# A change to a kernel

A Trainium2 kernel in Tile. Each change is traced through the code before it is run; then its result is given, and at the end why.

## The inputs

The reference program's inputs, by name, type and shape:

~~~text
x: float32 [1, 2048, 256]
ctx_2048: float32 [1, 1601, 512]
mask_S_fk1: float32 [2048]
mask_S_fk0: float32 [2048]
L0_xattn_Wq: float32 [256, 1024]
L0_xattn_Wk: float32 [512, 1024]
L0_xattn_Wv: float32 [512, 1024]
L0_xattn_Wo: float32 [1024, 256]
L0_xattn_bo: float32 [256]
L0_xattn_token_indices_A: int32 [2]
L0_xattn_token_indices_B: int32 [2]
L1_xattn_wq: float32 [256, 256]
L1_xattn_wk: float32 [512, 64]
L1_xattn_wv: float32 [512, 64]
L1_xattn_wo: float32 [256, 256]
L1_xattn_norm_w: float32 [256]
L2_xattn_Wq: float32 [256, 1024]
L2_xattn_Wk: float32 [512, 1024]
L2_xattn_Wv: float32 [512, 1024]
L2_xattn_Wo: float32 [1024, 256]
L2_xattn_bo: float32 [256]
L2_xattn_token_indices_A: int32 [2]
L2_xattn_token_indices_B: int32 [2]
L3_xattn_Wq: float32 [256, 1024]
L3_xattn_Wk: float32 [512, 1024]
L3_xattn_Wv: float32 [512, 1024]
L3_xattn_Wo: float32 [1024, 256]
L3_xattn_bo: float32 [256]
L3_xattn_token_indices_A: int32 [2]
L3_xattn_token_indices_B: int32 [2]
~~~

## The kernel

This version passes the check below.

~~~python
from collections import deque, namedtuple
from contextlib import ExitStack
import concourse.bass as bass
import concourse.tile as tile
from concourse import mybir
from concourse.bass import ts
from concourse.masks import make_identity
from concourse._compat import with_exitstack
FP = mybir.dt.float32
BF = mybir.dt.bfloat16
I32 = mybir.dt.int32
AF = mybir.ActivationFunctionType
ALU = mybir.AluOpType
AX = mybir.AxisListType
PSUM = bass.MemoryType.PSUM
P = 128
QB = 512
SUPPRESS = 20.0
EPS = 1e-5
Piece = namedtuple("Piece", "run cost shared", defaults=(True,))
def spans(total, step):
    return [(a, min(step, total - a)) for a in range(0, total, step)]
@with_exitstack
def tile_cross_attention_stack(ctx: ExitStack, tc: tile.TileContext, t: dict, out: bass.AP):
    nc = tc.nc
    x, cond = t["x"], t["ctx_2048"]
    _, S, C = x.shape
    _, T, CT = cond.shape
    NQ = S // P
    NC = C // P
    NCT = CT // P
    NB = S // QB
    QT = QB // P
    TCH = spans(T, P)
    NT = len(TCH)
    TBK = spans(T, 512)
    NK = len(TBK)
    TAIL, NTAIL = TBK[-1]
    masked_names = ["L0_xattn_", "L2_xattn_", "L3_xattn_"]
    NP = 22
    LAST_ADDED = 6
    const = ctx.enter_context(tc.tile_pool(name="const", bufs=1))
    weights = ctx.enter_context(tc.tile_pool(name="weights", bufs=2))
    heads = ctx.enter_context(tc.tile_pool(name="heads", bufs=2))
    probs = ctx.enter_context(tc.tile_pool(name="probs", bufs=NP))
    work = ctx.enter_context(tc.tile_pool(name="work", bufs=2))
    small = ctx.enter_context(tc.tile_pool(name="small", bufs=2))
    dram = ctx.enter_context(tc.tile_pool(name="dram", bufs=1, space=bass.MemoryType.DRAM))
    ps_o = ctx.enter_context(tc.tile_pool(name="ps_o", bufs=1, space=PSUM))
    ps_m = ctx.enter_context(tc.tile_pool(name="ps_m", bufs=1, space=PSUM))
    scores_pools = ctx.enter_context(ExitStack())
    ident = const.tile([P, P], FP, name="ident")
    make_identity(nc, ident)
    ones = const.tile([P, P], FP, name="ones")
    nc.vector.memset(ones, 1.0)
    class Scores:
        turn = 0
        def by_pairs(self):
            scores_pools.close()
            self.pairs = scores_pools.enter_context(tc.tile_pool(name="ps_s", bufs=2, space=PSUM))
            self.third = scores_pools.enter_context(tc.tile_pool(name="ps_b", bufs=1, space=PSUM))
            self.banks = None
        def singly(self):
            scores_pools.close()
            self.pairs = self.third = None
            self.banks = scores_pools.enter_context(tc.tile_pool(name="ps_t", bufs=6, space=PSUM))
        def pair(self, shape=(2, QB)):
            return self.pairs.tile([P, *shape], FP, name="s")
        def b(self):
            return self.third.tile([P, 2, QB], FP, name="b")
        def heads(self, three):
            if self.banks:
                return [self.banks.tile([P, 1, QB], FP, name="t") for _ in range(2)]
            self.turn += 1
            return [self.b() if three and self.turn % 3 == 0 else self.pair()]
    psum = Scores()
    psum.by_pairs()
    xs = const.tile([P, NB, NC, QB], FP, name="xs")
    xT_dram = [dram.tile([NB, P, NC, QB], FP, name=f"xT{l}") for l in range(4)]
    ctxT_dram = dram.tile([P, NCT, T], FP, name="ctxT")
    NL = len(masked_names)
    NTOK = 4 * NL
    def token_numbers():
        idx = const.tile([P, NTOK], I32, name="tok_idx")
        for l, name in enumerate(masked_names):
            for s, which, queue in ((0, "A", nc.sync), (2, "B", nc.scalar)):
                queue.dma_start(
                    out=idx[:, 4 * l + s : 4 * l + s + 2],
                    in_=t[name + "token_indices_" + which]
                    .rearrange("(o s) -> o s", o=1).to_broadcast((P, 2)),
                )
        tok = const.tile([P, NTOK], FP, name="tok")
        nc.vector.tensor_copy(tok, idx)
        wrap = small.tile([P, NTOK], FP, name="wrap", bufs=1)
        nc.vector.tensor_scalar(wrap, tok, 0.0, float(T), ALU.is_lt, ALU.mult)
        nc.vector.tensor_tensor(tok, tok, wrap, ALU.add)
        return tok
    def key_order(tok):
        N = NT + NTAIL
        pos = probs.tile([P, N], FP, name="p")
        nc.gpsimd.iota(
            pos[:, :NT], pattern=[[P, NT]], base=0, channel_multiplier=1,
            allow_small_or_imprecise_dtypes=True,
        )
        nc.gpsimd.iota(
            pos[:, NT:], pattern=[[1, NTAIL]], base=TAIL, channel_multiplier=0,
            allow_small_or_imprecise_dtypes=True,
        )
        square = [P, NTOK, NTOK]
        def across(v):
            return v.rearrange("p (j o) -> p j o", o=1).to_broadcast(square)
        def along(v):
            return v.rearrange("p (o i) -> p o i", o=1).to_broadcast(square)
        before = probs.tile(square, FP, name="p")
        nc.gpsimd.memset(before, 1.0)
        nc.gpsimd.affine_select(
            before, before, pattern=[[1, NTOK], [-1, NTOK]], compare_op=ALU.is_gt, fill=0.0,
            base=0, channel_multiplier=0,
        )
        pair = probs.tile(square, FP, name="p")
        first = const.tile([P, NTOK], FP, name="first")
        keep = small.tile([P, NTOK], FP, name="keep", bufs=1)
        nc.vector.tensor_tensor(pair, across(tok), along(tok), ALU.is_equal)
        nc.vector.tensor_tensor(pair, pair, before, ALU.mult)
        nc.vector.tensor_reduce(first, pair, AX.X, ALU.max)
        nc.vector.tensor_scalar(first, first, 0.0, None, ALU.is_equal)
        nc.vector.scalar_tensor_tensor(first, tok, 0.0, first, ALU.is_ge, ALU.mult)
        nc.vector.scalar_tensor_tensor(first, tok, float(T), first, ALU.is_lt, ALU.mult)
        rank = const.tile([P, NTOK], FP, name="rank")
        nc.vector.tensor_tensor(pair, along(tok), across(tok), ALU.is_lt)
        nc.vector.tensor_tensor(pair, pair, along(first), ALU.mult)
        nc.vector.tensor_reduce(rank, pair, AX.X, ALU.add)
        count = small.tile([P, 1], FP, name="count", bufs=1)
        nc.vector.tensor_reduce(count, first, AX.X, ALU.add)
        where = small.tile([P, NTOK], FP, name="where", bufs=1)
        nc.vector.tensor_tensor(where, tok, rank, ALU.subtract)
        nc.vector.tensor_tensor(where, where, first, ALU.mult)
        nc.vector.tensor_scalar(keep, first, -4.0 * T, 4.0 * T, ALU.mult, ALU.add)
        nc.vector.tensor_tensor(where, where, keep, ALU.add)
        mine = small.tile([P, NTOK], FP, name="mine", bufs=1)
        nc.vector.tensor_tensor(mine, tok, first, ALU.mult)
        src = const.tile([P, N], FP, name="src")
        def sources(a, b):
            n = b - a
            wide = [P, n, NTOK]
            def tokens_of(v):
                return v.rearrange("p (o j) -> p o j", o=1).to_broadcast(wide)
            def at_positions(v):
                return v.rearrange("p (n o) -> p n o", o=1).to_broadcast(wide)
            test = probs.tile(wide, FP, name="p")
            spec = probs.tile([P, n], FP, name="p")
            place = probs.tile([P, n], FP, name="p")
            to, at = src[:, a:b], pos[:, a:b]
            nc.vector.tensor_tensor(test, at_positions(at), tokens_of(where), ALU.is_ge)
            nc.vector.tensor_reduce(to, test, AX.X, ALU.add)
            nc.vector.tensor_tensor(to, to, at, ALU.add)
            nc.vector.tensor_scalar(place, at, count, float(T), ALU.add, ALU.subtract)
            nc.vector.scalar_tensor_tensor(to, place, 0.0, to, ALU.is_lt, ALU.mult)
            nc.vector.tensor_tensor(test, at_positions(place), tokens_of(rank), ALU.is_equal)
            nc.vector.tensor_tensor(test, test, tokens_of(mine), ALU.mult)
            nc.vector.tensor_reduce(spec, test, AX.X, ALU.add)
            nc.vector.tensor_tensor(to, to, spec, ALU.add)
        rows = const.tile([P, NT], I32, name="src_rows")
        sources(0, NT)
        nc.vector.tensor_copy(rows, src[:, :NT])
        return rows, src[:, NT:], lambda: sources(NT, N)
    def width(c):
        return sum(m for _, m in TCH[c : c + 2])
    def context_slice(c, held):
        a = TCH[c][0]
        n = width(c)
        ct = work.tile([P, NCT, 2 * P], FP, name="ct", bufs=3)
        nc.sync.dma_start(out=ct[:, :, :n], in_=ctxT_dram[:, :, a : a + n])
        held[c] = lambda k: ct[:, k, :n]
    def gather(c):
        rows = probs.tile([P, 2, CT], FP, name="p")
        for d, (_, m) in enumerate(TCH[c : c + 2]):
            nc.gpsimd.indirect_dma_start(
                out=rows[:m, d, :], out_offset=None, in_=cond[0],
                in_offset=bass.IndirectOffsetOnAxis(ap=src_rows[:m, c + d : c + d + 1], axis=0),
            )
        return rows
    def first_context_slice(c, rows):
        ct = work.tile([P, NCT, 2 * P], FP, name="ct", bufs=3)
        pt = psum.b().rearrange("p d (k j) -> p d k j", j=P)
        chunks = TCH[c : c + 2]
        for d, (_, m) in enumerate(chunks):
            for k in range(NCT):
                nc.tensor.transpose(pt[:, d, k, :m], rows[:m, d, ts(k, P)], ident[:m, :m])
        a, n, m = TCH[c][0], width(c), chunks[0][1]
        nc.scalar.copy(
            ct[:, :, :n].rearrange("p k (d j) -> p d k j", j=m), pt[:, : len(chunks), :, :m]
        )
        nc.sync.dma_start(out=ctxT_dram[:, :, a : a + n], in_=ct[:, :, :n])
        return lambda k: ct[:, k, :n]
    RA, RB, RE = 0, 3, 6
    HALVES = (0, 64)
    tail_keys = [const.tile([P, NTAIL], BF, name=f"tail_keys{l}") for l in range(NL)]
    bias_rows = const.tile([P, S], BF, name="bias_rows")
    def three_parts(src, shape, put):
        rest = src
        for i in range(2):
            part = small.tile([P, *shape], BF, name=f"part{i}")
            nc.vector.tensor_copy(part, rest)
            nc.vector.tensor_copy(put(i), part)
            less = small.tile([P, *shape], FP, name=f"less{i}")
            nc.vector.tensor_tensor(less, rest, part, ALU.subtract)
            rest = less
        nc.vector.tensor_copy(put(2), rest)
    def masks_parts():
        masks = probs.tile([P, 2, NQ], FP, name="p")
        with nc.allow_non_contiguous_dma(reason="2048 values of a mask, once"):
            nc.sync.dma_start(out=masks[:, 0, :], in_=t["mask_S_fk1"].rearrange("(n p) -> p n", p=P))
            nc.sync.dma_start(out=masks[:, 1, :], in_=t["mask_S_fk0"].rearrange("(n p) -> p n", p=P))
        parts = const.tile([P, 6, NQ], FP, name="mask_parts")
        def make():
            nc.vector.tensor_scalar(masks, masks, -1.0, 1.0, ALU.mult, ALU.add)
            nc.vector.tensor_scalar(masks, masks, -SUPPRESS, None, ALU.mult)
            for m in range(2):
                three_parts(masks[:, m, :], [NQ], lambda i: parts[:, 3 * m + i, :])
        return parts, make
    def bias_rows_of(b):
        bias_cols = probs.tile([P, QT, P], FP, name="p")
        nc.gpsimd.memset(bias_cols, 0.0)
        for h in HALVES:
            nc.gpsimd.tensor_copy(
                bias_cols[:, :, h + RA : h + RE],
                mask_parts[:, :, b * QT : (b + 1) * QT].rearrange("p r q -> p q r"),
            )
        def transposed():
            pt = ps_m.tile([P, QT, P], FP, name="pm")
            for q in range(QT):
                nc.tensor.transpose(pt[:, q, :], bias_cols[:, q, :], ident)
            nc.vector.tensor_copy(bias_rows[:, ts(b, QB)], pt.rearrange("p a b -> p (a b)"))
        return Piece(transposed, 0.5)
    row_of = const.tile([P, 2], FP, name="row_of")
    for j, (r0, r1) in enumerate(((RA, RB), (RB, RE))):
        for h in HALVES:
            nc.vector.tensor_reduce(
                row_of[h : h + 64, j : j + 1], ident[h : h + 64, h + r0 : h + r1], AX.X, ALU.add
            )
    def token_marks(l):
        marks = probs.tile([P, 2, NTAIL], FP, name="p")
        for to, j in ((0, 0), (1, 2)):
            nc.vector.tensor_scalar(
                marks[:, to, :], src_tail, tok[:, 4 * l + j : 4 * l + j + 1], None,
                ALU.is_equal,
            )
            nc.vector.scalar_tensor_tensor(
                marks[:, to, :], src_tail, tok[:, 4 * l + j + 1 : 4 * l + j + 2],
                marks[:, to, :], ALU.is_equal, ALU.max,
            )
        only = probs.tile([P, NTAIL], FP, name="p")
        nc.vector.tensor_tensor(only, marks[:, 0, :], marks[:, 1, :], ALU.is_gt)
        nc.vector.tensor_scalar(tail_keys[l], only, row_of[:, 0:1], None, ALU.mult)
        nc.vector.scalar_tensor_tensor(
            tail_keys[l], marks[:, 1, :], row_of[:, 1:2], tail_keys[l], ALU.mult, ALU.add
        )
    QUARTERS = (0, 32, 64, 96)
    bo_of = []
    normw = const.tile([P, NC], FP, name="normw")
    den_rows = const.tile([P, 4], FP, name="den_rows")
    one_row = const.tile([P, 1], FP, name="one_row")
    sel = const.tile([64, 4, 4, 32], FP, name="sel")
    def small_constants():
        with nc.allow_non_contiguous_dma(reason="columns of 256 values"):
            for name in masked_names:
                bo_of.append(const.tile([P, NC], FP, name="bo_" + name))
                nc.gpsimd.dma_start(out=bo_of[-1], in_=t[name + "bo"].rearrange("(k p) -> p k", p=P))
            nc.gpsimd.dma_start(out=normw, in_=t["L1_xattn_norm_w"].rearrange("(k p) -> p k", p=P))
        nc.gpsimd.memset(sel, 0.0)
        for h, r in enumerate(QUARTERS):
            nc.gpsimd.tensor_copy(den_rows[:, h : h + 1], ident[:, r + 16 : r + 17])
            nc.gpsimd.tensor_copy(
                sel[:, :, h, :16], ident[:64, :64].rearrange("p (g d) -> p g d", d=16)
            )
        nc.vector.tensor_reduce(one_row, den_rows, AX.X, ALU.add)
    factors = dram.tile([NB, P, QT], FP, name="factors")
    def two_values(v, wv, c, ct):
        f = wv.shape[2]
        chunks = TCH[c : c + 2]
        m = chunks[0][1]
        pv = ps_m.tile([P, QB // P, P], FP, name="pm")
        for d, (_, md) in enumerate(chunks):
            for k in range(NCT):
                nc.tensor.matmul(
                    pv[:md, d, :f], ct(k)[:, d * P : d * P + md], wv[:, k, :],
                    start=(k == 0), stop=(k == NCT - 1),
                )
        nc.scalar.copy(v[:m, c : c + len(chunks), :], pv[:m, : len(chunks), :f])
    class Block:
        pass
    class Masked:
        BLOCKS, HEADS = 8, 2
        SUBS = [(0, 1)]
        def __init__(self, l):
            self.l, self.name = l, masked_names[l]
        def load(self, n):
            u = Block()
            u.layer, u.n = self, n
            u.kT = u.v = None
            u.wq = weights.tile([P, NC, P], FP, name="wq")
            u.wk = weights.tile([P, NCT, P], FP, name="wk", bufs=1)
            u.wv = weights.tile([P, NCT, P], FP, name="wv", bufs=1)
            for to, w in ((u.wq, "Wq"), (u.wk, "Wk"), (u.wv, "Wv")):
                nc.sync.dma_start(
                    out=to,
                    in_=t[self.name + w][:, ts(n, P)].rearrange("(k p) f -> p k f", p=P),
                )
            return u
        def load_wo(self, u):
            u.wo = weights.tile([P, C], FP, name="wo")
            nc.sync.dma_start(out=u.wo, in_=t[self.name + "Wo"][ts(u.n, P), :])
        def projections(self, u):
            def keys(c, ct):
                if u.kT is None:
                    u.kT = heads.tile([P, T], FP, name="kT")
                a, n = TCH[c][0], width(c)
                pk = ps_m.tile([P, QB], FP, name="pm")[:, :n]
                for k in range(NCT):
                    nc.tensor.matmul(pk, u.wk[:, k, :], ct(k), start=(k == 0), stop=(k == NCT - 1))
                nc.scalar.copy(u.kT[:, a : a + n], pk)
            def values(c, ct):
                if u.v is None:
                    u.v = heads.tile([P, NT, P], FP, name="v")
                two_values(u.v, u.wv, c, ct)
            return keys, values
        def own_keys(self, u):
            return []
        def own_values(self, u):
            return []
        def query_pieces(self, unit):
            xt = unit.transposed_x()
            def queries():
                unit.q = heads.tile([P, QB], FP, name="q", bufs=3)
                pq = ps_m.tile([P, QB], FP, name="pm")
                for k in range(NC):
                    nc.tensor.matmul(
                        pq, unit.u.wq[:, k, :], xt[:, k, :], start=(k == 0), stop=(k == NC - 1)
                    )
                nc.scalar.mul(unit.q, pq, 64 ** -0.5)
            return [(11, Piece(queries, 2.0))]
    class Grouped:
        BLOCKS = 4
        SUBS = [(0, 1, 2, 3)]
        name = "L1_xattn_"
        ks = vs = None
        def load(self, n):
            u = Block()
            u.layer, u.n = self, n
            u.kT = u.v = None
            if n == 0:
                self.wk = weights.tile([P, NCT, 64], FP, name="wk", bufs=1)
                self.wv = weights.tile([P, NCT, 64], FP, name="wv", bufs=1)
                for to, w in ((self.wk, "wk"), (self.wv, "wv")):
                    nc.sync.dma_start(
                        out=to, in_=t[self.name + w].rearrange("(k p) f -> p k f", p=P)
                    )
            u.wq = weights.tile([P, NC, 4, 32], FP, name="wq")
            nc.gpsimd.memset(u.wq, 0.0)
            with nc.allow_non_contiguous_dma(reason="16 columns of a head at a time"):
                for k in range(NC):
                    nc.sync.dma_start(
                        out=u.wq[:, k, :, :16],
                        in_=t[self.name + "wq"][ts(k, P), ts(n, 64)].rearrange(
                            "p (h d) -> p h d", d=16
                        ),
                    )
            for k in range(NC):
                nc.gpsimd.tensor_scalar(
                    u.wq[:, k], u.wq[:, k], normw[:, k : k + 1], None, ALU.mult
                )
            return u
        def load_wo(self, u):
            u.wo = weights.tile([P, C], FP, name="wo")
            nc.gpsimd.memset(u.wo, 0.0)
            for h, r in enumerate(QUARTERS):
                nc.sync.dma_start(
                    out=u.wo[r : r + 16, :],
                    in_=t[self.name + "wo"][64 * u.n + 16 * h : 64 * u.n + 16 * h + 16, :],
                )
        def projections(self, u):
            if u.n:
                return None
            def keys(c, ct):
                if self.ks is None:
                    self.ks = heads.tile([64, T], FP, name="ks", bufs=1)
                a, n = TCH[c][0], width(c)
                pk = ps_m.tile([P, QB], FP, name="pm")[:64, :n]
                for k in range(NCT):
                    nc.tensor.matmul(
                        pk, self.wk[:, k, :], ct(k), start=(k == 0), stop=(k == NCT - 1)
                    )
                nc.scalar.copy(self.ks[:, a : a + n], pk)
            def values(c, ct):
                if self.vs is None:
                    self.vs = heads.tile([P, NT, 64], FP, name="vs", bufs=1)
                two_values(self.vs, self.wv, c, ct)
            return keys, values
        def own_keys(self, u):
            def spread(a, n):
                if u.kT is None:
                    u.kT = heads.tile([P, T], FP, name="kT")
                pk = ps_m.tile([P, QB], FP, name="pm")[:, :n]
                nc.tensor.matmul(
                    pk, sel[:, u.n].rearrange("p h d -> p (h d)"), self.ks[:, a : a + n],
                    start=True, stop=True,
                )
                nc.scalar.activation(u.kT[:, a : a + n], pk, AF.Identity, bias=one_row)
            return [Piece(lambda a=a, n=n: spread(a, n), n / 512) for a, n in TBK]
        def own_values(self, u):
            def spread():
                u.v = heads.tile([P, NT, 32], FP, name="v")
                nc.gpsimd.memset(u.v, 0.0)
                nc.gpsimd.memset(u.v[:, :, 16:17], 1.0)
                for c0, n, m in ((0, NT - 1, P), (NT - 1, 1, TCH[-1][1])):
                    nc.gpsimd.tensor_copy(
                        u.v[:m, c0 : c0 + n, :16], self.vs[:m, c0 : c0 + n, ts(u.n, 16)]
                    )
            return [Piece(spread, 0.0)]
        def query_pieces(self, unit):
            xt = unit.transposed_x()
            factor = work.tile([P, QB], FP, name="factor")
            src = factors[unit.b].rearrange("p q -> (p q)").rearrange("(o n) -> o n", o=1)
            nc.sync.dma_start(out=factor, in_=src.to_broadcast((P, QB)))
            def queries():
                unit.q = heads.tile([P, QB], FP, name="q", bufs=3)
                pq = ps_m.tile([P, QB], FP, name="pm")
                for k in range(NC):
                    nc.tensor.matmul(
                        pq, unit.u.wq[:, k].rearrange("p h d -> p (h d)"), xt[:, k, :],
                        start=(k == 0), stop=(k == NC - 1),
                    )
                nc.vector.tensor_tensor(unit.q, pq, factor, ALU.mult)
            return [(7, Piece(queries, 2.0))]
    layers = [Masked(0), Grouped(), Masked(1), Masked(2)]
    def first_x(b):
        pt = psum.pair()
        for k in range(NC):
            for q in range(QT):
                nc.tensor.transpose(pt[:, k, ts(q, P)], x_rows[b][:, q, ts(k, P)], ident)
        nc.scalar.copy(xs[:, b], pt)
    def keep(l, b):
        nc.sync.dma_start(out=xT_dram[l][b], in_=xs[:, b])
    def norm_factors(l, b):
        held = {}
        def squares():
            held["x"] = work.tile([P, NC, QB], FP, name="xT")
            nc.scalar.activation(held["x"], xs[:, b], AF.Square)
        def rms():
            pt = ps_m.tile([P, QT], FP, name="pm")
            for q in range(QT):
                for k in range(NC):
                    nc.tensor.matmul(
                        pt[:, q : q + 1], held["x"][:, k, columns(q)], ones[:, :1],
                        start=(k == 0), stop=(k == NC - 1),
                    )
            by = small.tile([P, QT], FP, name="rms")
            nc.vector.tensor_scalar(by, pt, 16.0 / C, 16.0 * EPS, ALU.mult, ALU.add)
            nc.scalar.activation(by, by, AF.Sqrt)
            nc.vector.reciprocal(by, by)
            with nc.allow_non_contiguous_dma(reason="512 values, four at a time"):
                nc.sync.dma_start(out=factors[b], in_=by)
        return [
            (11, Piece(lambda: keep(l, b), 0.0)), (11, Piece(squares, 0.0)),
            (12, Piece(rms, 1.5)),
        ]
    def rows_of_x(b):
        pt = psum.pair((QT, C))
        for q in range(QT):
            for k in range(NC):
                nc.tensor.transpose(pt[:, q, ts(k, P)], xs[:, b, k, ts(q, P)], ident)
        x_rows_of[b] = work.tile([P, QT, C], FP, name="ct", bufs=3)
        nc.scalar.copy(x_rows_of[b], pt)
    x_rows_of = {}
    def rows_out(b, rows, q, n):
        nc.sync.dma_start(
            out=out[0, b * QB + q * P : b * QB + (q + n) * P, :].rearrange(
                "(n p) c -> p n c", p=P
            ),
            in_=rows[:, q : q + n, :],
        )
    def columns(q):
        return slice(q, QB, QT)
    def on_all_partitions(cols, to):
        n = cols.shape[1]
        rows = dram.tile([4, P, QT], FP, name="cols", bufs=4)[:n]
        with nc.allow_non_contiguous_dma(reason="1024 values, four at a time"):
            nc.sync.dma_start(out=rows.rearrange("h p q -> p h q"), in_=cols)
        for tile_, heads_ in to:
            src = rows[heads_].rearrange("(o h) p q -> o (h p q)", o=1)
            nc.sync.dma_start(out=tile_, in_=src.to_broadcast(tile_.shape))
    class Unit:
        def __init__(self, l, u, b, sub):
            self.l, self.u, self.b, self.sub = l, u, b, sub
            self.layer = u.layer
            self.pair = self.layer.SUBS[sub]
            self.masked = isinstance(self.layer, Masked)
            self.p = [None] * NT
            self.final = self.l == len(layers) - 1 and u.n == self.layer.BLOCKS - 1
            self.very_last = self.final and b == NB - 1
            self.added = LAST_ADDED if self.very_last else NT
        def rows(self, h):
            size = P // len(self.pair)
            return slice(size * h, size * h + size)
        def transposed_x(self):
            if self.masked and self.u.n == 0:
                return xs[:, self.b]
            xt = work.tile([P, NC, QB], FP, name="xT")
            nc.sync.dma_start(out=xt, in_=xT_dram[self.l][self.b])
            return xt
        def masked_scores(self, c):
            a, m = TCH[c]
            s = psum.pair()
            for h in range(2):
                r = self.rows(h)
                nc.tensor.matmul(
                    s[:m, h, :], self.u.kT[r, a : a + m], self.q[r, :],
                    start=True, stop=(a != TAIL),
                )
            if a == TAIL:
                for h in range(2):
                    r = self.rows(h)
                    nc.tensor.matmul(
                        s[:m, h, :], tail_keys[self.layer.l][r, :], bias_rows[r, ts(self.b, QB)],
                        start=False, stop=True,
                    )
            p = self.p[c] = probs.tile([P, 2, QB], FP, name="p")
            nc.scalar.copy(p[:m], s[:m])
            if c == 1:
                self.top = work.tile([P, 2, QB], FP, name="top", bufs=1)
                nc.vector.tensor_tensor(self.top, s, self.p[0], ALU.max)
            elif c:
                nc.vector.tensor_tensor(self.top[:m], s[:m], self.top[:m], ALU.max)
        def row_maxima(self, i, h, s):
            full = QT * (NK - 1)
            r = self.rows(h)
            if i < full:
                q, k = divmod(i, NK - 1)
                todo = [(q, *TBK[k], 0)]
            else:
                todo = [(q, TAIL, NTAIL, q * NTAIL) for q in range(QT)]
            for q, a, n, at in todo:
                nc.tensor.matmul(
                    s[:, at : at + n], self.q[r, columns(q)], self.u.kT[r, a : a + n],
                    start=True, stop=True,
                )
                yield
        def row_maximum(self, i, h, s):
            if i == 0 and h == 2:
                self.top = small.tile([P, 4, QT, NK], FP, name="row_top")
            of = slice(h, h + s.shape[1])
            q, k = divmod(i, NK - 1)
            if q < QT:
                nc.vector.tensor_reduce(self.top[:, of, q, k : k + 1], s, AX.X, ALU.max)
            else:
                nc.vector.tensor_reduce(
                    self.top[:, of, :, NK - 1],
                    s[:, :, : QT * NTAIL].rearrange("p h (q k) -> p h q k", k=NTAIL),
                    AX.X, ALU.max,
                )
        def maxima(self):
            ntop = small.tile([P, len(self.pair), QT], FP, name="ntop")
            if self.masked:
                pt = psum.pair((2, QT, P))
                for h in range(2):
                    for q in range(QT):
                        nc.tensor.transpose(pt[:, h, q, :], self.top[:, h, columns(q)], ident)
                nc.vector.tensor_reduce(ntop, pt, AX.X, ALU.max, negate=True)
                self.spread = work.tile([P, 2, QB], FP, name="spread", bufs=1)
                on_all_partitions(
                    ntop, [(self.spread.rearrange("n h q -> n (h q)"), slice(0, 2))]
                )
            else:
                nc.vector.tensor_reduce(ntop, self.top, AX.X, ALU.max, negate=True)
                on_all_partitions(
                    ntop,
                    [(self.q[r + 16 : r + 17, :], slice(h, h + 1)) for h, r in enumerate(QUARTERS)],
                )
        def maxima_spread(self):
            self.less = psum.b()
            nc.scalar.copy(self.less, self.spread)
        def subtract(self, c):
            m = TCH[c][1]
            nc.vector.tensor_tensor(self.p[c][:m], self.p[c][:m], self.less[:m], ALU.add)
        def masked_exp(self, c):
            m = TCH[c][1]
            p = self.p[c]
            nc.scalar.activation(p[:m], p[:m], AF.Exp)
            if c == 0:
                self.sums = work.tile([P, 2, QB], FP, name="sums")
                nc.gpsimd.tensor_copy(self.sums, p)
            elif c < self.added:
                nc.gpsimd.tensor_tensor(self.sums[:m], self.sums[:m], p[:m], ALU.add)
        def scores_again(self, c, h, s):
            a, m = TCH[c]
            r = self.rows(h)
            nc.tensor.matmul(
                s[:m], self.u.kT[r, a : a + m], self.q[r, :], start=True, stop=True
            )
            yield
        def grouped_exp(self, c, h, s):
            m = TCH[c][1]
            if h % 2 == 0:
                p = probs.tile([P, 2, QB], FP, name="p")
                self.p[c] = (self.p[c] or ()) + (p,)
            of = slice(h % 2, h % 2 + s.shape[1])
            nc.scalar.activation(self.p[c][h // 2][:m, of, :], s[:m], AF.Exp)
        def values(self, c, part=None):
            u = self.u
            _, m = TCH[c]
            if c == 0 and not part:
                self.po = ps_o.tile([P, QB], FP, name="po")
            for h in range(len(self.pair)):
                r = self.rows(h)
                if self.masked:
                    to, v, p = self.po[r, :], u.v[:m, c, r], self.p[c][:m, h, :]
                else:
                    at = ts(part, QB // 2)
                    to, v = self.po[r, at], u.v[:m, c, :]
                    p = self.p[c][h // 2][:m, h % 2, at]
                nc.tensor.matmul(
                    to, v, p, start=(c == 0 and not part), stop=(c == NT - 1 and part != 0)
                )
            if self.masked and self.very_last:
                if c == 0:
                    self.dens = ps_m.tile([P, QB], FP, name="pm")
                todo = [self.p[c]] if c >= self.added else []
                if c == NT - 1:
                    todo.append(self.sums)
                for p in todo:
                    k = m if p is self.p[c] else P
                    for h in range(2):
                        nc.tensor.matmul(
                            self.dens[self.rows(h), :], ones[:k, :64], p[:k, h, :],
                            start=(c == self.added), stop=(p is self.sums),
                        )
            if c == NT - 1 and part != 0:
                if self.masked and self.very_last:
                    self.oT = work.tile([P, 2, QB], FP, name="spread", bufs=1)[:, 0, :]
                else:
                    self.oT = work.tile([P, QB], FP, name="oT", bufs=1)
                nc.scalar.copy(self.oT, self.po)
        @property
        def last(self):
            return self.sub == len(self.layer.SUBS) - 1
        def denominators(self):
            rden = small.tile([P, len(self.pair), QT], FP, name="rden")
            if self.masked:
                h = 0
                for pt in psum.heads(False):
                    of = range(h, h + pt.shape[1])
                    pt = pt.rearrange("p h (q k) -> p h q k", k=P)
                    for h in of:
                        for q in range(QT):
                            nc.tensor.transpose(
                                pt[:, h - of[0], q, :], self.sums[:, h, columns(q)], ident
                            )
                    h += 1
                    nc.vector.tensor_reduce(rden[:, of[0] : h, :], pt, AX.X, ALU.add)
                nc.vector.reciprocal(rden, rden)
            else:
                pd = ps_m.tile([P, QT, 4], FP, name="pm")
                for q in range(QT):
                    nc.tensor.matmul(
                        pd[:, q, :], self.oT[:, columns(q)], den_rows, start=True, stop=True
                    )
                nc.vector.reciprocal(rden, pd.rearrange("p q h -> p h q"))
            self.by = work.tile([P, QB], FP, name="by", bufs=1)
            on_all_partitions(
                rden,
                [(self.by[self.rows(h)], slice(h, h + 1)) for h in range(len(self.pair))],
            )
        def divide(self):
            nc.gpsimd.tensor_tensor(self.oT, self.oT, self.by, ALU.mult)
        def project(self):
            k = 0
            for py in psum.heads(False):
                of = range(k, k + py.shape[1])
                for k in of:
                    nc.tensor.matmul(
                        py[:, k - of[0], :], self.u.wo[:, ts(k, P)], self.oT, start=True, stop=True
                    )
                k += 1
                if self.masked and self.u.n == self.layer.BLOCKS - 1 - (self.l == len(layers) - 1):
                    for j in of:
                        bo, to = bo_of[self.layer.l][:, j : j + 1], xs[:, self.b, j, :]
                        nc.vector.scalar_tensor_tensor(
                            to, py[:, j - of[0], :], bo, to, ALU.add, ALU.add
                        )
                else:
                    to = xs[:, self.b, of[0] : k, :]
                    nc.vector.tensor_tensor(to, py, to, ALU.add)
        def project_rows(self, py=None):
            py = py or psum.pair((QT, C))
            for q in range(QT):
                nc.tensor.matmul(
                    py[:, q, :], self.oT[:, ts(q, P)], self.u.wo, start=True, stop=True
                )
            rows = x_rows_of[self.b]
            nc.vector.tensor_tensor(rows, py, rows, ALU.add)
            for q in (0, QT // 2):
                rows_out(self.b, rows, q, QT // 2)
        def x_below(self):
            pairs = [psum.pair(), psum.pair()]
            self.py = [pairs[q // 2][:, q % 2, :C] for q in range(QT)]
            for q in range(QT):
                for k in range(NC):
                    nc.tensor.matmul(
                        self.py[q][:, ts(k, P)], xs[:, self.b, k, ts(q, P)], ident,
                        start=(k == 0), stop=False,
                    )
        def quarters(self, before):
            rden = work.tile([P, NC, QB], FP, name="xT")[:, 0, :]
            for q in range(QT):
                nc.vector.reciprocal(rden[:, ts(q, P)], self.dens[:, ts(q, P)])
                nc.gpsimd.tensor_tensor(
                    self.oT[:, ts(q, P)], self.oT[:, ts(q, P)], rden[:, ts(q, P)], ALU.mult
                )
            before.project_rows(psum.b().rearrange("p a (b c) -> p (a b) c", c=C))
            rows = work.tile([P, QT, C], FP, name="ct", bufs=3)
            for q in range(QT):
                nc.tensor.matmul(
                    self.py[q], self.oT[:, ts(q, P)], self.u.wo, start=False, stop=True,
                )
                nc.scalar.copy(rows[:, q, :], self.py[q])
                rows_out(self.b, rows, q, 1)
        def finish(self):
            if self.very_last:
                return [(0, Piece(lambda: self.quarters(of[len(units) - 2]), 2.0))]
            if self.final:
                found = [
                    (2, Piece(self.denominators, 1.0, False)), (5, Piece(self.divide, 0.0)),
                ]
                if self.b < NB - 2:
                    found.append((10 - 2 * self.b, Piece(self.project_rows, 2.0, False)))
                return found
            last = 10 if self.masked else 8
            return [
                (2 if self.masked else 3, Piece(self.denominators, 1.0, not self.masked)),
                (5, Piece(self.divide, 0.0)), (last, Piece(self.project, 2.0, False)),
            ]
    blocks = [(l, n) for l, layer in enumerate(layers) for n in range(layer.BLOCKS)]
    tok = token_numbers()
    made = {(0, 0): layers[0].load(0)}
    x_rows = [probs.tile([P, QT, C], FP, name="p") for _ in range(NB)]
    for b in range(NB):
        nc.scalar.dma_start(
            out=x_rows[b], in_=x[0, ts(b, QB), :].rearrange("(n p) c -> p n c", p=P)
        )
    mask_parts, make_mask_parts = masks_parts()
    src_rows, src_tail, tail_sources = key_order(tok)
    context_rows = deque(gather(c) for c in range(0, NT, 2))
    units = []
    for i, (l, n) in enumerate(blocks):
        for b in range(NB):
            for sub in range(len(layers[l].SUBS)):
                units.append((i, b, sub))
    of = {}
    def unit_of(k):
        if k not in of:
            i, b, sub = units[k]
            of[k] = Unit(blocks[i][0], made[blocks[i]], b, sub)
        return of[k]
    for b in range(NB):
        first_x(b)
        if b == 0:
            for _, piece in layers[0].query_pieces(unit_of(0)):
                piece.run()
    tail_sources()
    make_mask_parts()
    biases = [bias_rows_of(b) for b in range(NB)]
    first_keys, first_values = layers[0].projections(made[0, 0])
    slices = {}
    def first_context(i):
        c = 2 * i
        if c < NT:
            slices[c] = first_context_slice(c, context_rows.popleft())
    def first_block(i):
        if 2 * i + 2 < NT:
            first_keys(2 * i + 2, slices[2 * i + 2])
        first_context(i + 2)
        if 0 <= 2 * i < NT:
            first_values(2 * i, slices[2 * i])
    first_context(0)
    first_block(-1)
    def first_unit(i):
        if i < NT / 2:
            first_block(i)
        if i == 1:
            layers[0].load_wo(made[0, 0])
            for b in range(NB):
                keep(0, b)
                pieces.at(2 * i + 2 + 2 * b, [(0, biases[b])])
        if i == 3:
            token_marks(0)
        if i == 7:
            small_constants()
            for l in range(1, NL):
                token_marks(l)
            start_block(0)
    class Pieces:
        def __init__(self):
            self.fill, self.later = deque(), deque()
            self.due = {}
            self.credit = 0.0
        def at(self, step, found):
            for steps, piece in found:
                self.due.setdefault(step + steps, []).append(piece)
        def own(self, steps):
            cost, taken = 0.0, False
            for step in steps:
                for piece in self.due.pop(step, ()):
                    piece.run()
                    cost += piece.cost
                    taken |= piece.shared and piece.cost > 0
            return cost, taken
        def pair(self, steps, pairs):
            cost, taken = self.own(steps)
            many = len(self.fill) + len(self.later) > pairs
            while self.fill and not taken and (many or not cost):
                piece = self.fill.popleft()
                piece.run()
                cost += piece.cost
                taken = piece.shared and piece.cost > 0
        def steps(self, steps, share):
            self.credit = max(min(self.credit + share, 2.5), -2.5)
            cost, taken = self.own(steps)
            self.credit -= cost
            while self.fill and not taken and self.credit >= self.fill[0].cost / 2:
                piece = self.fill.popleft()
                piece.run()
                self.credit -= piece.cost
                taken = piece.shared and piece.cost > 0
        def release(self):
            self.fill.extend(self.later)
            self.later.clear()
        def flush(self):
            self.release()
            while self.fill:
                self.fill.popleft().run()
        def left(self):
            return sum(piece.cost for queue in (self.fill, self.later) for piece in queue)
    pieces = Pieces()
    def start_block(i):
        if i + 1 == len(blocks):
            start = units.index((i, 0, 0)) * NT
            for b, at in enumerate((2, 12, 38, NB * NT + 9)):
                piece = Piece(lambda b=b: rows_of_x(b), 1.0, False)
                if b == NB - 1:
                    piece = Piece(lambda: of[len(units) - 1].x_below(), 2.0, False)
                pieces.at(start + at, [(0, piece)])
            return
        l, n = blocks[i + 1]
        layer = layers[l]
        nxt = made[l, n] = layer.load(n)
        loads, held = deque(), {}
        def chunks(make, cost):
            def piece(c):
                make(c, held[c])
                if loads:
                    loads.popleft()()
            loads.extend(lambda c=c: context_slice(c, held) for c in range(0, NT, 2))
            return [Piece(lambda c=c: piece(c), cost(c)) for c in range(0, NT, 2)]
        makers = layer.projections(nxt)
        first, second = [], []
        if makers:
            first = chunks(makers[0], lambda c: width(c) / P)
            second = chunks(makers[1], lambda c: float(len(TCH[c : c + 2])))
            for _ in range(3):
                loads.popleft()()
        first += layer.own_keys(nxt)
        second += layer.own_values(nxt)
        grouped = i and not isinstance(layers[blocks[i - 1][0]], Masked)
        (pieces.later if grouped else pieces.fill).extend(first)
        (pieces.later if i else pieces.fill).extend(second)
    def after(k):
        i, b, _ = units[k]
        l, n = blocks[i]
        if n + 1 < layers[l].BLOCKS or not of[k].last:
            return []
        if l + 1 == len(layers):
            return []
        if isinstance(layers[l + 1], Masked):
            return [(11, Piece(lambda: keep(l + 1, b), 0.0))]
        return norm_factors(l + 1, b)
    DELAY, LAG = 5, 2
    N = len(units) * NT
    class Step:
        def __init__(self, step):
            self.step = step
            self.ka, self.ca = divmod(step, NT)
            kb, self.cb = divmod(step - NT - DELAY, NT)
            self.kv, self.cv = divmod(step - NT - DELAY - LAG, NT)
            self.scoring = unit_of(self.ka) if self.ka < len(units) else None
            self.exping = of[kb] if 0 <= kb < len(units) else None
            self.valuing = of[self.kv] if 0 <= self.kv < len(units) else None
        def begin(self):
            if not self.scoring or self.ca:
                return
            i, b, sub = units[self.ka]
            place = b * len(self.scoring.layer.SUBS) + sub
            if place == 0:
                pieces.flush()
                if i:
                    start_block(i)
            if place == 2 and i + 1 < len(blocks):
                layers[blocks[i + 1][0]].load_wo(made[blocks[i + 1]])
        def end(self):
            if self.scoring and self.ca == 7 and self.ka + 1 < len(units):
                ahead = unit_of(self.ka + 1)
                pieces.at(self.step - self.ca, ahead.layer.query_pieces(ahead))
            if self.valuing and self.cv == NT - 1:
                k = self.kv
                pieces.at(self.step, self.valuing.finish() + after(k))
                if units[k + 1 : k + 2] and units[k + 1][0] != units[k][0]:
                    pieces.release()
        def units_left(self):
            per_block = NB * len(self.scoring.layer.SUBS)
            _, b, sub = units[self.ka]
            return per_block - (b * len(self.scoring.layer.SUBS) + sub) - self.ca / NT
        def share(self):
            if self.scoring:
                left = self.units_left()
                return (pieces.left() + 5.0 * left) / (NT * left)
            return 0.0
        def grouped(self, three):
            def bank(tiles, j):
                return tiles[j][:, 0, :] if len(tiles) == 2 else tiles[0][:, j, :]
            scoring = self.scoring if self.scoring and not self.scoring.masked else None
            exping = self.exping if self.exping and not self.exping.masked else None
            valuing = self.valuing if self.valuing and not self.valuing.masked else None
            for part in range(2):
                tops = psum.heads(three) if scoring else []
                exps = psum.heads(three) if exping else []
                of_tops, of_exps = 2 * (1 - part), 2 * part
                going = []
                for j in range(2):
                    if tops:
                        going.append(scoring.row_maxima(self.ca, of_tops + j, bank(tops, j)))
                    if exps:
                        going.append(exping.scores_again(self.cb, of_exps + j, bank(exps, j)))
                while going:
                    going = [of_head for of_head in going if next(of_head, going) is None]
                for j, tile_ in enumerate(tops):
                    scoring.row_maximum(self.ca, of_tops + j, tile_)
                for j, tile_ in enumerate(exps):
                    exping.grouped_exp(self.cb, of_exps + j, tile_)
                if valuing:
                    valuing.values(self.cv, part)
    def masked(unit):
        return unit and unit.masked
    for first in range(0, N + NT + DELAY + LAG + 16, 2):
        pair = [Step(first), Step(first + 1)]
        if any(masked(x.scoring) for x in pair):
            if psum.banks:
                psum.by_pairs()
        elif pair[0].exping and not pair[0].exping.masked and not psum.banks:
            psum.singly()
        kn, cn = divmod(first + 2 - NT - DELAY, NT)
        ahead = of[kn] if cn == 0 and 0 <= kn < len(units) and of[kn].masked else None
        three = not ahead and not any(masked(x.exping) for x in pair)
        for x in pair:
            x.begin()
        for x in pair:
            if masked(x.exping):
                if x.cb == 0 and x is pair[1]:
                    x.exping.maxima_spread()
                x.exping.subtract(x.cb)
        for x in pair:
            if masked(x.scoring):
                x.scoring.masked_scores(x.ca)
        ends = all(masked(x.valuing) for x in pair) and pair[0].cv == NT - 1
        if ends:
            pair[0].valuing.values(NT - 1)
        for x in pair:
            if masked(x.exping):
                x.exping.masked_exp(x.cb)
        if ahead:
            ahead.maxima_spread()
        if not ends:
            for x in pair:
                if masked(x.valuing):
                    x.valuing.values(x.cv)
        first_unit(first // 2)
        together = masked(pair[0].scoring) and (masked(pair[1].exping) or not pair[1].exping)
        for x in pair:
            x.grouped(three)
            x.end()
            if not together:
                pieces.steps([x.step], x.share())
        if together:
            pieces.pair([first, first + 1], round(pair[0].units_left() * NT / 2))
        if ends:
            pair[1].valuing.values(0)
        for x in pair:
            if x.scoring and x.ca == NT - 1:
                x.scoring.maxima()
    last = {}
    order = mybir.DependencyInfo(mybir.DependencyClass.NoSync, mybir.DependencyReason.DATA)
    for ins in nc.cur_bb.bb.instructions:
        if ins.engine in (nc.tensor.engine, nc.scalar.engine, nc.vector.engine):
            if ins.engine in last:
                tc.add_manual_dep(ins, last[ins.engine].name, order, reason="written order")
            last[ins.engine] = ins
_PARTS = {
    "L0_xattn_": ["Wq", "Wk", "Wv", "Wo", "bo", "token_indices_A", "token_indices_B"],
    "L1_xattn_": ["wq", "wk", "wv", "wo", "norm_w"],
    "L2_xattn_": ["Wq", "Wk", "Wv", "Wo", "bo", "token_indices_A", "token_indices_B"],
    "L3_xattn_": ["Wq", "Wk", "Wv", "Wo", "bo", "token_indices_A", "token_indices_B"],
}
_INS = ["x", "ctx_2048", "mask_S_fk1", "mask_S_fk0"] + [p + n for p, ns in _PARTS.items() for n in ns]
def kernel(**inputs):
    import numpy as _np
    import concourse.bacc as _bacc
    import concourse.tile as _tile
    from concourse import mybir as _mybir
    from concourse.bass_utils import run_bass_kernel_spmd as _run
    nc = _bacc.Bacc("TRN2", target_bir_lowering=False, num_devices=1)
    arrays, aps = {}, {}
    for name in _INS:
        a = _np.ascontiguousarray(inputs[name])
        arrays[f"in_{name}_dram"] = a
        aps[name] = nc.dram_tensor(
            f"in_{name}_dram", a.shape, _mybir.dt.from_np(a.dtype), kind="ExternalInput"
        ).ap()
    shape = arrays["in_x_dram"].shape
    out = nc.dram_tensor("out_0_dram", shape, _mybir.dt.float32, kind="ExternalOutput").ap()
    with _tile.TileContext(nc) as tc:
        tile_cross_attention_stack(tc, aps, out)
    r = _run(nc, [arrays], core_ids=[0])
    return r.results[0]["out_0_dram"]
~~~

## The check

Each version is built for the chip and then run in the instruction-level simulator with its race detector on. The run must end, and the outputs must be finite and agree with the reference within bounds. A version can fail by a data race, a semaphore race, a deadlock, NaN or inf, wrong values, a read of memory that it has not written, or a refusal by the build. The simulator fills memory that was never written with NaN and refuses most reads of bytes that still belong to an earlier tile. Tile gives a tile its slot at its first write; tiles of one tag take their slots in the order in which the code first writes them, while other ready work may be reordered; a deadlock over slots is found when the kernel is built. The race detector takes semaphore waits and drains, with what follows from them, as order. Queue order serves between TensorE's matmuls and transposes, except in the row-tile case below; on another engine it does not order a compute instruction's write after an earlier compute instruction's read, whatever the distance. It also counts as data races, when nothing orders them, two engines on one PSUM bank and 32-partition quadrant, reads included; two matmuls from different row tiles of one tiling mode into one bank and quadrant; and two Pool instructions in which different Q7 cores both read or both write the same 16 partitions, the cores being counted from each operand's start partition. A wait on an engine's compute instruction covers its earlier compute instructions. Most reads of SBUF or PSUM bytes last written under another tensor's name are refused, padding included.

## Change 1, to the kernel above

~~~diff
--- before.py
+++ after.py
@@ -81,16 +81,19 @@
     NL = len(masked_names)
     NTOK = 4 * NL
     def token_numbers():
-        idx = const.tile([P, NTOK], I32, name="tok_idx")
+        idx = small.tile([1, NTOK], I32, name="tok_idx", bufs=1)
         for l, name in enumerate(masked_names):
             for s, which, queue in ((0, "A", nc.sync), (2, "B", nc.scalar)):
                 queue.dma_start(
                     out=idx[:, 4 * l + s : 4 * l + s + 2],
-                    in_=t[name + "token_indices_" + which]
-                    .rearrange("(o s) -> o s", o=1).to_broadcast((P, 2)),
-                )
+                    in_=t[name + "token_indices_" + which].rearrange("(o s) -> o s", o=1),
+                )
+        row = small.tile([1, NTOK], FP, name="tok_row", bufs=1)
+        nc.vector.tensor_copy(row, idx)
+        pt = ps_m.tile([P, NTOK], FP, name="pm")
+        nc.tensor.matmul(pt, ones[:1, :], row, start=True, stop=True)
         tok = const.tile([P, NTOK], FP, name="tok")
-        nc.vector.tensor_copy(tok, idx)
+        nc.vector.tensor_copy(tok, pt)
         wrap = small.tile([P, NTOK], FP, name="wrap", bufs=1)
         nc.vector.tensor_scalar(wrap, tok, 0.0, float(T), ALU.is_lt, ALU.mult)
         nc.vector.tensor_tensor(tok, tok, wrap, ALU.add)
@@ -208,13 +211,19 @@
             rest = less
         nc.vector.tensor_copy(put(2), rest)
     def masks_parts():
-        masks = probs.tile([P, 2, NQ], FP, name="p")
-        with nc.allow_non_contiguous_dma(reason="2048 values of a mask, once"):
-            nc.sync.dma_start(out=masks[:, 0, :], in_=t["mask_S_fk1"].rearrange("(n p) -> p n", p=P))
-            nc.sync.dma_start(out=masks[:, 1, :], in_=t["mask_S_fk0"].rearrange("(n p) -> p n", p=P))
+        rows = small.tile([2 * NQ, P], FP, name="mask_rows", bufs=1)
+        for m, name in enumerate(("mask_S_fk1", "mask_S_fk0")):
+            nc.sync.dma_start(
+                out=rows[m * NQ : (m + 1) * NQ, :], in_=t[name].rearrange("(n p) -> n p", p=P)
+            )
         parts = const.tile([P, 6, NQ], FP, name="mask_parts")
         def make():
-            nc.vector.tensor_scalar(masks, masks, -1.0, 1.0, ALU.mult, ALU.add)
+            pt = ps_m.tile([P, 2, NQ], FP, name="pm")
+            nc.tensor.transpose(
+                pt.rearrange("p m n -> p (m n)"), rows, ident[: 2 * NQ, : 2 * NQ]
+            )
+            masks = probs.tile([P, 2, NQ], FP, name="p")
+            nc.vector.tensor_scalar(masks, pt, -1.0, 1.0, ALU.mult, ALU.add)
             nc.vector.tensor_scalar(masks, masks, -SUPPRESS, None, ALU.mult)
             for m in range(2):
                 three_parts(masks[:, m, :], [NQ], lambda i: parts[:, 3 * m + i, :])
@@ -266,7 +275,9 @@
         with nc.allow_non_contiguous_dma(reason="columns of 256 values"):
             for name in masked_names:
                 bo_of.append(const.tile([P, NC], FP, name="bo_" + name))
+                nc.vector.memset(bo_of[-1], 0.0)
                 nc.gpsimd.dma_start(out=bo_of[-1], in_=t[name + "bo"].rearrange("(k p) -> p k", p=P))
+            nc.vector.memset(normw, 0.0)
             nc.gpsimd.dma_start(out=normw, in_=t["L1_xattn_norm_w"].rearrange("(k p) -> p k", p=P))
         nc.gpsimd.memset(sel, 0.0)
         for h, r in enumerate(QUARTERS):
@@ -730,7 +741,8 @@
                 return [(0, Piece(lambda: self.quarters(of[len(units) - 2]), 2.0))]
             if self.final:
                 found = [
-                    (2, Piece(self.denominators, 1.0, False)), (5, Piece(self.divide, 0.0)),
+                    (4 if self.b == NB - 2 else 2, Piece(self.denominators, 1.0, False)),
+                    (7, Piece(self.divide, 0.0)),
                 ]
                 if self.b < NB - 2:
                     found.append((10 - 2 * self.b, Piece(self.project_rows, 2.0, False)))
@@ -845,7 +857,7 @@
     def start_block(i):
         if i + 1 == len(blocks):
             start = units.index((i, 0, 0)) * NT
-            for b, at in enumerate((2, 12, 38, NB * NT + 9)):
+            for b, at in enumerate((2, 12, 38, NB * NT + 12)):
                 piece = Piece(lambda b=b: rows_of_x(b), 1.0, False)
                 if b == NB - 1:
                     piece = Piece(lambda: of[len(units) - 1].x_below(), 2.0, False)
~~~

### Trace

1. Hunks in order.
 - (a) `token_numbers`: `idx` shrinks to [1, 12] in `small` and takes one row per DMA. New `tok_row` [1, 12]. New `pm` tile in `ps_m`, filled by a K=1 matmul with `ones[:1, :]`, then copied to `tok`.
 - (b) `masks_parts`: new `mask_rows` [2*NQ, P] in `small`, loaded by two sync DMAs. The transpose to `pm` and the `probs` tile `masks` now both appear inside `make`.
 - (c) `small_constants`: VectorE memsets of `bo_of[-1]` and `normw` before their Pool DMAs.
 - (d) `finish` for `final`: denominators at 4 for b == NB-2, divide at 7.
 - (e) `x_below` moves from NB*NT+9 to NB*NT+12.

2. Sizes from the code. Four offsets with `b == NB - 1` give NB=4, so S=2048 and NQ=16. The copy out of `pt` in `first_context_slice` fixes NCT=4 (512 = 4*128). `first_x` and `rows_of_x` give NC=2, C=256. `row_maxima` needs NT = 4*(NK-1)+1. A `p` tile lives from its scoring to its value step NT+7 later, so pairs keep NT+9 tiles, and NP=22 gives NT=13. T itself lies above 1536.

3. Hunk (a), who writes what. `ones` is memset before `token_numbers()` is called. Each layer's two DMAs write `idx[:, 4l:4l+2]` and `idx[:, 4l+2:4l+4]`; for l=0,1,2 all 12 columns are covered before `nc.vector.tensor_copy(row, idx)`. The source view `(o s) -> o s` is [1, 2], matching the destination. The matmul has `lhsT` [1, 128] and `rhs` [1, 12], output [128, 12], 48 bytes in one bank, fp32 to PSUM, start=True. Each output is 1.0*token, an integer below 2^24. The copy reads PSUM as VectorE may, with one PSUM operand. Exactness matters for `ALU.is_equal`; a product with 1.0 and no other summand stays exact in fp32.

4. Could the first `pm` tile block a later one? `ps_m` has bufs=1. The tile is freed by the copy to `tok`, which depends on DMAs, earlier VectorE work and the matmul. The next `pm` is `queries` of unit 0, written later, and the one after is the mask transpose. Each has its reader directly behind it, so no holder waits on its successor. The matmul uses a small row tile, but the next writer of that bank waits for the VectorE release, so it cannot overlap a matmul from another row tile.

5. Hunk (b), indices. Row m*16+n of `rows` holds mask_m[n*128 : n*128+128]. The transpose with `ident[:32, :32]` puts it at `pt[p, m, n]`, which is mask_m[n*128+p], the same value the old `(n p) -> p n` DMA gave. Partitions 0–15 and 16–31 are both written before the read, all 128 columns. The output is 128x32 fp32, 128 bytes, in one bank. `tensor_scalar(masks, pt, ...)` has one PSUM input and an SBUF output. `masks` is fully written there before the in-place multiply and `three_parts`.

6. Does the later first write of `masks` upset the 22 `p` slots? New order: x_rows 0–3, pos 4, before 5, pair 6, three of `sources` 7–9, gathers 10–16, tail `sources` 17–19, masks 20, bias 21–24, unit tiles from 25. All of 0–21 fit at once. Bias 22–24 can take the slots of x_rows 0–2, whose transposes in `first_x` are already written. Even with strict rotation, unit tile j reuses 3+j, or 5+j once `token_marks(0)` has taken two after j=7.
 Gather i then meets j=5+i, from j=8. At pair f=5, tile 11 needs gather 6, which `first_context(6)` reads at `first_unit(4)`, earlier. At f=4, tile 9 needs gather 4, already read. No slot cycle appears, and the live count after `make` is as before.

7. Written-order edges. The closing loop chains TensorE, ScalarE and VectorE in code order. The new matmul and transpose wait only on DMAs, `ident`, `ones` and earlier VectorE work, all written earlier, so these edges make no cycle.

8. Space, since the pools look full. Taking T=1600 as a probe value and 32-byte rounding:
 - `probs` 22*4096 = 90112.
 - `work`: ct 12288, xT 8192, factor 4096, top 4096, spread 4096, sums 8192, oT 2048, by 2048 = 45056.
 - `heads`: kT 12800, v 13312, q 6144, ks 6400, vs 3328 = 41984.
 - `weights` 4*2048 = 8192.
 - `const` about 25184 before, `small` about 1504 before.
 The old total is 212032. The change moves 64 bytes from `const` to `small` and adds 64 + 512, giving 212608. The Trainium skill's SBUF page leaves about 208 KiB, or about 212,800 bytes, after the DMA scratch. That fits by about 200 bytes. A larger T would cost 12 bytes per key in kT and ks, and more in the tail tiles, so a residual risk remains.

9. Hunk (c). The memset covers [P, 2] and the Pool DMA then rewrites the same bytes. This is a write after write on one tile under one name, which Tile's dependency tracking orders by a semaphore. Readers (`u.wq` scaling, `bo` in `project`) come after the DMA in code. A zero left behind would need the DMA to go first, and the tracked dependency forbids it.

10. Hunk (d), times relative to `start`, the last block's first step. Unit b finishes its values at 13b+32.
 - b=0: denominators 34, divide 39, project_rows 42.
 - b=1: finish 45, denominators 47, divide 52, project_rows 53.
 - b=2: finish 58, denominators 62, divide 65, projected inside `quarters` at 71.
 Does any projection read `oT` undivided? 39<42, 52<53 and 65<71 say no; for b=1 the steps 52 and 53 run in order. `oT` has bufs=1: its next writes come at 45 and 58, after the projections at 42 and 53; the very last unit uses `spread` instead. `by` is rewritten at 47 and 62, after divides at 39 and 52.

11. Hunk (e). `x_below` now runs at 52+12 = 64 and holds both `ps_s` slots until `quarters`. Does a pair user fall between 64 and 71? Scoring ends at 51, with `maxima` after it; denominators of b=2 take a pair at 62, before 64, and release it by the reduce. `project_rows` of b=2 passes `psum.b()`. The other bank user, `self.dens`, is in `pm` from step 65, and masked denominators do not touch `pm`. Had denominators moved to 4 with `x_below` left at 61, the pairs would be held first; the shift to 64 keeps the order. x_below reads `xs` of b=3, whose last `project` is at 29.

12. Weighing: no unordered access, no unwritten read, no wrong index was found. The riskiest new access is the read of `pt` in `make`; its bytes are all written by the one transpose of the fully loaded `rows`, closed by the `rows[m * NQ : (m + 1) * NQ, :]` DMAs. The one unclosed matter is the SBUF sum, where 576 bytes are added near the limit. The forecast is a pass, with a build refusal for space as the main alternative.

Verdict before the run: it passes the check (chance of passing: 80 in 100).

### Result

The version passed the check. It also gave the right result on a Trainium2 chip.

## Why change 1 passed

A near version deadlocked:

~~~text
DeadlockException: Deadlock detected!
Tile s_30777 (needed by I-30778, InstMatmult from kernel.py::667) is waiting for a slot of tag 's' (without tag= or offset=, a tile's tag is its name) of pool 'ps_s' (bufs=2); all of that tag's slots are held by s_30757, s_30758.
If the tiles on a line above must be live at the same time, raise bufs= for their tag or give some of them another tag.
  line 1041, in kernel: with _tile.TileContext(nc) as tc:
~~~

From that version to this one:

~~~diff
--- before.py
+++ after.py
@@ -858,5 +858,5 @@
         if i + 1 == len(blocks):
             start = units.index((i, 0, 0)) * NT
-            for b, at in enumerate((2, 12, 38, NB * NT + 9)):
+            for b, at in enumerate((2, 12, 38, NB * NT + 12)):
                 piece = Piece(lambda b=b: rows_of_x(b), 1.0, False)
                 if b == NB - 1:
~~~

The easiest place to break is the tag `s`, with `bufs=2`. `x_below` takes `[psum.pair(), psum.pair()]` and holds both slots until `quarters` copies `self.py` out. With NT=13, unit b=2 ends its values at step 13*2+32 = 58, counted from the last block's start. The new `4 if self.b == NB - 2` puts its `denominators`, which need one more pair, at 62.

`NB * NT + 12` puts `x_below` at 64, after that pair is taken and reduced. `quarters` follows at 71, and its `before.project_rows` brings its own two-bank tile through `psum.b()`.

The near version differs only in `NB * NT + 9`, step 61. Both pairs were then held before 62. The transposes of `denominators` wait for a slot that is freed only after `quarters`, which is written later and is chained behind them by the "written order" edges.

The message fits: `s_30777`, needed by InstMatmult I-30778, waits while `s_30757` and `s_30758` hold both slots. Line 667, counted by the hunk headers, is the `nc.tensor.transpose(` of `denominators`, and the two holders carry consecutive numbers, as `[psum.pair(), psum.pair()]` in `x_below` would give them. In the kernel before the change, `denominators` at 58+2 = 60 preceded 61. The rule comes from the code and the message.

The trace in hindsight. The forecast was right, and step 11 decided it: it counted 62 before 64 and said that with `x_below` "left at 61, the pairs would be held first", which is the near version's deadlock.

Step 7 is false in "wait only on DMAs, `ident`, `ones` and earlier VectorE work". The mask transpose also waits for the single `pm` slot of `queries`, released by ScalarE's `nc.scalar.mul(unit.q, pq, 64 ** -0.5)`. That is written earlier, so no cycle follows.

Step 12 named the read of `pt` in `make` as riskiest and did not mention the `s` slots.

Step 8 rested on a guessed T=1600; its sums recount to 212608. The build settles that the space suffices, and confirms step 6, which found no cycle over the `p` slots.

To carry over. When a piece that takes a PSUM slot is delayed, recompute its step against any piece that holds all slots of that tag until a later consumer, and confirm that the delayed one is still written and released first.
